# A change to a kernel

A Trainium2 kernel in raw Bass. Each change is traced through the code before it is run; then its result is given, and at the end why.

## The inputs

From the reference program:

~~~python
kernel_name = 'mk_vit_tower_d1_tok_img2048_r4_e84625'
_drawn_inputs = setup_inputs
def setup_inputs(seed: int=0):
    np.random.seed(seed)
    _w = jnp.asarray
    def _rec_inputs():
        import jax
        import jax.numpy as jnp
        _rk = jax.random.key(seed)
        x = -0.00178296 + 0.498989 * jax.random.normal(jax.random.fold_in(_rk, 1), (32, 256, 64, 2), jnp.float32)
        return x
    x = _rec_inputs()
    def _L0_tok_setup():
        import jax, jax.numpy as jnp
        import numpy as np
        H, N, CCH, LLEN = (256, 64, 1, 512)
        key = jax.random.key(seed)
        k1, k2 = jax.random.split(key, 2)
        log_dt = jax.random.uniform(k1, (H,), jnp.float32, float(np.log(0.001)), float(np.log(0.1)))
        C = 0.5 * jax.random.normal(k2, (CCH, H, N, 2), jnp.float32)
        log_w_real = jnp.full((H, N), float(np.log(0.5)), jnp.float32)
        w_imag = jnp.broadcast_to(np.pi * jnp.arange(N, dtype=jnp.float32), (H, N)) + jnp.zeros((H, N), jnp.float32)
        return {'C': C, 'log_dt': log_dt, 'log_w_real': log_w_real, 'w_imag': w_imag, 'L': LLEN}
    _L0_tok_all = _L0_tok_setup()
    _L0_tok_in = {k: v for k, v in _L0_tok_all.items() if k in ('log_dt', 'log_w_real', 'w_imag')}
    del _L0_tok_all
    def _L0_attn_setup():
        import jax, jax.numpy as jnp
        import numpy as np
        key = jax.random.key(seed)
        B, C, N = (8, 64, 512)
        x = jax.random.normal(key, (B, C, N), dtype=jnp.float32)
        return {'x': x}
    _L0_attn_all = _L0_attn_setup()
    _L0_attn_in = {k: v for k, v in _L0_attn_all.items() if k in ()}
    del _L0_attn_all
    def _L0_ffn_setup():
        import jax, jax.numpy as jnp
        import numpy as np
        B, S, D, E, FF, TOPK = (4, 512, 512, 8, 128, 2)
        key = jax.random.key(seed)
        k0, k1, k2, k3, k4 = jax.random.split(key, 5)
        x = jax.random.normal(k0, (B, S, D), dtype=jnp.float32)
        router_w = jax.random.normal(k1, (E, D), dtype=jnp.float32) * 0.02
        w1 = jax.random.normal(k2, (E, D, FF), dtype=jnp.float32) * 0.02
        w2 = jax.random.normal(k3, (E, FF, D), dtype=jnp.float32) * 0.02
        w3 = jax.random.normal(k4, (E, D, FF), dtype=jnp.float32) * 0.02
        return {'x': x, 'router_w': router_w, 'w1': w1, 'w2': w2, 'w3': w3}
    _L0_ffn_all = _L0_ffn_setup()
    _L0_ffn_in = {k: v for k, v in _L0_ffn_all.items() if k in ('router_w', 'w1', 'w2', 'w3')}
    del _L0_ffn_all
    return {'x': x, 'L0_tok_log_dt': _L0_tok_in['log_dt'], 'L0_tok_log_w_real': _L0_tok_in['log_w_real'], 'L0_tok_w_imag': _L0_tok_in['w_imag'], 'L0_ffn_router_w': _L0_ffn_in['router_w'], 'L0_ffn_w1': _L0_ffn_in['w1'], 'L0_ffn_w2': _L0_ffn_in['w2'], 'L0_ffn_w3': _L0_ffn_in['w3']}
def setup_inputs(seed=0):
    import zlib
    import numpy as np
    out = dict(_drawn_inputs(seed))
    spreads = {'L0_tok_log_w_real': (-0.6931471824645996, 0.2)}
    factors = {'L0_ffn_router_w': 3.686, 'L0_ffn_w1': 3.312, 'L0_ffn_w2': 3.242, 'L0_ffn_w3': 3.251}
    for name, (base, spread) in spreads.items():
        noise = np.random.default_rng([zlib.crc32(name.encode()), seed]).standard_normal(out[name].shape)
        drawn = base * np.exp(spread * noise) if base else spread * noise
        out[name] = jnp.asarray(drawn.astype(out[name].dtype))
    for name, factor in factors.items():
        out[name] = (out[name] * factor).astype(out[name].dtype)
    return out
~~~

## The kernel

This version passes the check below. Parts that the changes do not touch are left out, as marked.

~~~python
import math
import concourse.bass as bass
from concourse import mybir
from contextlib import ExitStack
F32 = mybir.dt.float32
BF16 = mybir.dt.bfloat16
F16 = mybir.dt.float16
I32 = mybir.dt.int32
U32 = mybir.dt.uint32
ALU = mybir.AluOpType
ACT = mybir.ActivationFunctionType
AX_X = mybir.AxisListType.X
P = 128
FINE = 128
FINE_LO = 16
EPS = 1e-5
DMA = 16
TURN = 6.2831850
HALF_TURN = 3.1415925
ROUND = 12582912.0
LOG2E = 1.0 / math.log(2.0)
TWO_PI = 2.0 * math.pi
LN2_PARTS = (0.693359375, math.log(2.0) - 0.693359375)
TWO_PI_PARTS = (6.28125, 1.9340515136718750e-3, TWO_PI - 6.28125 - 1.9340515136718750e-3)
TAYLOR = [1.0 / math.factorial(k) for k in range(7, 0, -1)]
HALVINGS = 6
EXPM1_LOW = -32.0
FIRST_UPS = 2
GROUP = 8
class Chain:
    def __init__(self, engine, semaphore, start=0):
        self.engine, self.semaphore, self.start, self.count = engine, semaphore, start, 0
    def step(self, instruction, held=None):
        self.count += 1
        instruction.then_inc(self.semaphore, 1)
        self.engine.wait_ge(self.semaphore, self.start + self.count)
        if held is not None:
            self.engine.sem_inc(held, 1)
def transpose(nc, out, in_, ident, start=True, stop=True):
    return nc.tensor.matmul(out, in_, ident, is_transpose=True, start=start, stop=stop, skip_group_check=True)
def load_c(sp, D, T, g, p, c_here):
    N = D["w_imag"].shape[0]
    for half in range(2):
        for exchanged in range(2):
            sp.dma_start(T["c"][p][half * N:(half + 1) * N, exchanged, :, :],
                         D["c"][half ^ exchanged, :, bass.ds(g * GROUP, GROUP), :]).then_inc(c_here[p], DMA)
def build_tables(nc, D, T, sem, c_here):
    H = D["log_dt"].shape[0]
    N = D["w_imag"].shape[0]
    M = T["coarse_b"].shape[1] + 1
    POWERS = [a0 for a0 in range(FINE_LO)] + [FINE_LO * a1 for a1 in range(FINE // FINE_LO)] \
        + [FINE * m for m in range(1, M)]
    HI0 = FINE_LO
    CO0 = HI0 + FINE // FINE_LO
    ALL = len(POWERS)
    LO_HALF = FINE_LO // 2
    def by_power(table):
        return T[table][:].rearrange("p h a -> p a h")
    log_dt_here = sem("log_dt_here")
    inputs_here = sem("inputs_here")
    consts_set = sem("consts_set")
    pool_chain = sem("pool_chain")
    v_chain = sem("v_chain")
    re_ready = sem("re_ready")
    angle_ready = sem("angle_ready")
    decay_ready = sem("decay_ready")
    lo_turns = sem("lo_turns")
    hi_turns = sem("hi_turns")
    sines_ready = sem("sines_ready")
    waves_ready = sem("waves_ready")
    abs_ready = sem("abs_ready")
    v_known = sem("v_known")
    sin_v_ready = sem("sin_v_ready")
    hi_scaled = sem("hi_scaled")
    with nc.Block() as block:
        @block.sync
        def _(sp):
            sp.dma_start(T["logs"][:, 0:H],
                         D["log_dt"].rearrange("(a h) -> a h", a=1).to_broadcast([P, H])).then_inc(log_dt_here, DMA)
            for half in range(2):
                rows = slice(half * N, (half + 1) * N)
                sp.dma_start(T["w_imag"][rows, :], D["w_imag"][:, :]).then_inc(inputs_here, DMA)
                sp.dma_start(T["decay"][rows, :], D["log_w_real"][:, :]).then_inc(inputs_here, DMA)
            sp.dma_start(T["router_t"][:], D["router_t"].rearrange("(k p) e -> p k e", p=P)).then_inc(inputs_here, DMA)
            for g in range(2):
                load_c(sp, D, T, g, g, c_here)
        @block.gpsimd
        def _(pool):
            G = nc.gpsimd
            chain = Chain(pool, pool_chain)
            chain.step(G.memset(T["ident"][:], 0.0))
            chain.step(G.affine_select(out=T["ident"][:], in_=T["ident"][:], compare_op=ALU.not_equal, fill=1.0,
                                       base=0, pattern=[[-1, P]], channel_multiplier=1))
            chain.step(G.iota(T["ids_int"][:], pattern=[[1, T["expert_ids"].shape[1]]], base=0, channel_multiplier=0))
            G.tensor_copy(T["ident_b"][:], T["ident"][:]).then_inc(consts_set, 1)
            G.tensor_copy(T["ident16"][:], T["ident"][:]).then_inc(consts_set, 1)
            pool.wait_ge(inputs_here, 5 * DMA)
            rest = T["router_t"][:]
            for part in range(3):
                now = T["router_parts"][:, :, part, :]
                chain.step(G.tensor_copy(now, rest))
                if part < 2:
                    chain.step(G.tensor_tensor(rest, rest, now, ALU.subtract))
            G.tensor_copy(T["expert_ids"][:], T["ids_int"][:]).then_inc(consts_set, 1)
            G.memset(T["minus_half"][:], -0.5).then_inc(consts_set, 1)
            G.memset(T["quarter"][:], 0.5 * HALF_TURN).then_inc(consts_set, 1)
            pool.wait_ge(waves_ready, 1)
            hi = slice(HI0, CO0)
            G.tensor_tensor(T["cosine"][:, hi, :], T["cosine"][:, hi, :], T["size"][:, hi, :], ALU.mult)
            G.tensor_tensor(T["frac"][:, hi, :], T["frac"][:, hi, :], T["size"][:, hi, :], ALU.mult).then_inc(hi_scaled, 1)
            co = slice(CO0, ALL)
            G.tensor_tensor(T["coarse_a"], T["cosine"][:, co, :], T["size"][:, co, :], ALU.mult)
            G.tensor_tensor(T["coarse_b"][:], T["frac"][:, co, :], T["size"][:, co, :], ALU.mult)
            def low_cosines(some):
                G.tensor_tensor(by_power("lo_cos")[:, some, :], T["cosine"][:, some, :], T["size"][:, some, :], ALU.mult)
            pool.wait_ge(waves_ready, 2)
            low_cosines(slice(0, LO_HALF))
            pool.wait_ge(hi_scaled, 1)
            pool.wait_ge(v_known, 1)
            for to, v in (("sin_vi", "vi"), ("sin_vr", "vr")):
                G.tensor_tensor(T[to], T["frac"][:, hi, :], T[v][:].unsqueeze(1).to_broadcast([P, CO0 - HI0, H]), ALU.mult)\
                    .then_inc(sin_v_ready, 1)
            low_cosines(slice(LO_HALF, FINE_LO))
        @block.vector
        def _(dve):
            V = nc.vector
            step = Chain(dve, v_chain).step
            def horner(q, r):
                step(V.tensor_scalar(q, r, TAYLOR[0], None, ALU.mult))
                for c in TAYLOR[1:]:
                    step(V.scalar_tensor_tensor(out=q, in0=q, scalar=c, in1=r, op0=ALU.add, op1=ALU.mult))
            V.memset(T["signed_turn"][0:N, :], -TURN).then_inc(consts_set, 1)
            V.memset(T["signed_turn"][N:P, :], TURN).then_inc(consts_set, 1)
            dve.wait_ge(log_dt_here, DMA)
            x, k, r, dt, ki = (T[n][:] for n in ("logs", "k", "r", "dt", "ki"))
# ... lines 136 to 149 left out
            step(V.scalar_tensor_tensor(out=rad, in0=k, scalar=-TWO_PI_PARTS[0], in1=im, op0=ALU.mult, op1=ALU.add))
            for part in TWO_PI_PARTS[1:]:
                step(V.scalar_tensor_tensor(out=rad, in0=k, scalar=-part, in1=rad, op0=ALU.mult, op1=ALU.add))
            step(V.tensor_scalar(turns, rad, 1.0 / TWO_PI, None, ALU.mult))
            dve.wait_ge(decay_ready, 1)
            step(V.scalar_tensor_tensor(out=re, in0=decay, scalar=-1.0, in1=dt, op0=ALU.mult, op1=ALU.mult))
            V.sem_inc(re_ready, 1)
            step(V.tensor_scalar(rad, rad, HALF_TURN, -HALF_TURN, ALU.min, ALU.max))
            V.sem_inc(angle_ready, 1)
            for first, end, done in ((HI0, ALL, hi_turns), (0, HI0, lo_turns)):
                for i in range(first, end):
                    last = V.tensor_scalar(T["whole"][:, i, :], turns, float(POWERS[i]), ROUND, ALU.mult, ALU.add)
                step(last)
                step(V.tensor_scalar(T["whole"][:, first:end, :], T["whole"][:, first:end, :], ROUND, None, ALU.subtract))
                for i in range(first, end):
                    last = V.scalar_tensor_tensor(out=T["frac"][:, i, :], in0=turns, scalar=float(POWERS[i]),
                                                  in1=T["whole"][:, i, :], op0=ALU.mult, op1=ALU.subtract)
                last.then_inc(done, 1)
            y, e = T["y"][:], T["e"][:]
            step(V.tensor_scalar(y, re, EXPM1_LOW, 0.5 ** HALVINGS, ALU.max, ALU.mult))
            horner(e, y)
            for _ in range(HALVINGS):
                step(V.scalar_tensor_tensor(out=e, in0=e, scalar=2.0, in1=e, op0=ALU.add, op1=ALU.mult))
            dve.wait_ge(sines_ready, 1)
            s, sh, er, ei = (T[n][:] for n in ("s", "sh", "er", "ei"))
            step(V.tensor_tensor(sh, sh, sh, ALU.mult))
            step(V.scalar_tensor_tensor(out=er, in0=e, scalar=1.0, in1=sh, op0=ALU.add, op1=ALU.mult))
            step(V.scalar_tensor_tensor(out=er, in0=er, scalar=-2.0, in1=e, op0=ALU.mult, op1=ALU.add))
# ... lines 178 to 181 left out
            step(V.tensor_tensor(d, d, t, ALU.add))
            step(V.reciprocal(d, d))
            step(V.tensor_tensor(gr, ei, wi, ALU.mult))
            step(V.tensor_tensor(t, er, decay, ALU.mult))
            step(V.tensor_tensor(gr, gr, t, ALU.subtract))
            step(V.tensor_tensor(gi, ei, decay, ALU.mult))
            step(V.tensor_tensor(t, er, wi, ALU.mult))
            step(V.tensor_tensor(gi, gi, t, ALU.add))
            lo, hi = slice(0, N), slice(N, P)
            vr, vi = T["vr"], T["vi"]
            step(V.scalar_tensor_tensor(out=vr[lo, :], in0=gr[lo, :], scalar=2.0, in1=d[lo, :], op0=ALU.mult, op1=ALU.mult))
            step(V.scalar_tensor_tensor(out=vi[lo, :], in0=gi[lo, :], scalar=-2.0, in1=d[lo, :], op0=ALU.mult, op1=ALU.mult))
            step(V.scalar_tensor_tensor(out=vr[hi, :], in0=gi[hi, :], scalar=2.0, in1=d[hi, :], op0=ALU.mult, op1=ALU.mult))
            step(V.scalar_tensor_tensor(out=vi[hi, :], in0=gr[hi, :], scalar=2.0, in1=d[hi, :], op0=ALU.mult, op1=ALU.mult))
            V.sem_inc(v_known, 1)
            dve.wait_ge(waves_ready, 2)
            step(V.tensor_tensor(by_power("lo_sin"), T["frac"][:, 0:HI0, :], T["size"][:, 0:HI0, :], ALU.mult))
            dve.wait_ge(hi_scaled, 1)
            co = T["cosine"][:, HI0:CO0, :]
            for to, v in (("hi_a", vr), ("hi_b", vi)):
                step(V.tensor_tensor(T[to], co, v[:].unsqueeze(1).to_broadcast([P, CO0 - HI0, H]), ALU.mult))
            dve.wait_ge(sin_v_ready, 1)
            V.tensor_tensor(T["hi_a"], T["hi_a"], T["sin_vi"], ALU.subtract)
            dve.wait_ge(sin_v_ready, 2)
            V.scalar_tensor_tensor(out=T["hi_b"], in0=T["hi_b"], scalar=-1.0, in1=T["sin_vr"],
                                   op0=ALU.mult, op1=ALU.subtract)
        @block.scalar
        def _(act):
            S = nc.scalar
            act.wait_ge(inputs_here, 5 * DMA)
            S.activation(T["decay"][:], T["decay"][:], ACT.Exp).then_inc(decay_ready, 1)
            act.wait_ge(re_ready, 1)
            for i in range(ALL):
                S.activation(T["size"][:, i, :], T["re"][:], ACT.Exp, scale=float(POWERS[i]))
            act.wait_ge(angle_ready, 1)
            S.activation(T["s"][:], T["rad"][:], ACT.Sin)
            S.activation(T["sh"][:], T["rad"][:], ACT.Sin, scale=0.5).then_inc(sines_ready, 1)
            act.wait_ge(consts_set, 7)
            for n, (turns, part) in enumerate(((hi_turns, slice(HI0, ALL)), (lo_turns, slice(0, HI0)))):
                act.wait_ge(turns, 1)
                S.activation(T["cosine"][:, part, :], T["frac"][:, part, :], ACT.Abs).then_inc(abs_ready, 1)
                act.wait_ge(abs_ready, n + 1)
                S.activation(T["frac"][:, part.start:min(part.stop, CO0), :], T["frac"][:, part.start:min(part.stop, CO0), :], ACT.Sin, scale=TURN)
                if n == 0:
                    S.activation(T["frac"][:, CO0:ALL, :], T["frac"][:, CO0:ALL, :], ACT.Sin,
                                 scale=T["signed_turn"][:, 0:1])
                S.activation(T["cosine"][:, part, :], T["cosine"][:, part, :], ACT.Sin, scale=-TURN,
                             bias=T["quarter"][:, 0:1]).then_inc(waves_ready, 1)
def mix_tokens(nc, D, T, W, PS, sem, c_here):
    H = D["log_dt"].shape[0]
    N = D["w_imag"].shape[0]
    M = T["coarse_b"].shape[1] + 1
    B = D["c"].shape[3]
    GROUPS = H // GROUP
    HALF = GROUP // 2
    A1 = FINE // FINE_LO
    ROWS = 2 * A1 + M - 1
# ... lines 239 to 248 left out
    def c_count(g, p):
        return (g - p) * 2 * DMA + 4 * DMA
    def low(table, q):
        return T[table][:, bass.ds(q * HALF, HALF), :].unsqueeze(2).to_broadcast([P, HALF, A1, FINE_LO])
    def kept_high(q):
        return T["hi_b"][:, :, bass.ds(q * HALF, HALF)].rearrange("p a h -> p h a")\
            .unsqueeze(3).to_broadcast([P, HALF, A1, FINE_LO])
    def stage(p):
        return W["stage"][p][:, 0:ROWS * GROUP].rearrange("p (a h) -> p a h", a=ROWS)
    def staged_high(p, first, s):
        return stage(p)[:, first:first + A1, s * HALF:(s + 1) * HALF].rearrange("p a h -> p h a")\
            .unsqueeze(3).to_broadcast([P, HALF, A1, FINE_LO])
    def staged_coarse(p):
        return stage(p)[:, 2 * A1:ROWS, :].unsqueeze(3).to_broadcast([P, M - 1, GROUP, B])
    def kept_coarse(g):
        return T["coarse_b"][:, :, bass.ds(g * GROUP, GROUP)].unsqueeze(3).to_broadcast([P, M - 1, GROUP, B])
    def over_steps(c):
        return c.unsqueeze(1).to_broadcast([P, M - 1, GROUP, B])
    turned = W["turned"][:, 0:(M - 1) * GROUP * B].rearrange("p (m h b) -> p m h b", m=M - 1, h=GROUP)
    with nc.Block() as block:
        @block.sync
        def _(sp):
            with sp.Fori(1, GROUPS // 2) as i:
                for p in range(2):
                    for readers in (p_first, p_part_ready, c_copied):
                        sp.wait_ge(readers, 2 * i + p - 1)
                    load_c(sp, D, T, 2 * i + p, p, c_here)
        @block.gpsimd
        def _(pool):
            G = nc.gpsimd
            def p_part(g, p, first):
                pool.wait_ge(c_here[p], c_count(g, p))
                if not first:
                    pool.wait_ge(p_ready, g)
                G.tensor_tensor(W["p_part"][:], kept_coarse(g), over_steps(T["c"][p][:, 1, :, :]), ALU.mult)\
                    .then_inc(p_part_ready, 1)
            def q_part(g, first):
                if not first:
                    pool.wait_ge(products_ready, 2 * g - 1)
                G.tensor_tensor(W["q_part"][0][:], kept_high(2 * g), low("lo_sin", 2 * g), ALU.mult)\
                    .then_inc(q_part_ready, 1)
            p_part(0, 0, True)
            q_part(0, True)
            p_part(1, 1, False)
            q_part(1, False)
            p_part(2, 0, False)
            with pool.Fori(1, GROUPS // 2 - 1) as i:
                for p in range(2):
                    q_part(2 * i + p, False)
                    p_part(2 * i + p + 1, 1 - p, False)
            q_part(GROUPS - 2, False)
            p_part(GROUPS - 1, 1, False)
            q_part(GROUPS - 1, False)
        @block.scalar
        def _(act):
            S = nc.scalar
            def put_stage(g, p, first):
                if not first:
                    act.wait_ge(q_part_too, g - 1)
                S.activation(stage(p), T["high"][:, :, bass.ds(g * GROUP, GROUP)], ACT.Copy).then_inc(staged, 1)
            def copy_c(g, p, first):
                act.wait_ge(c_here[p], c_count(g, p))
                if not first:
                    act.wait_ge(products_ready, 2 * (g - 1))
                S.activation(W["p"][p][:, 0, :, :], T["c"][p][:, 0, :, :], ACT.Copy).then_inc(c_copied, 1)
            def store(g, p):
                for s in range(2):
                    q = 2 * g + s
                    act.wait_ge(products_ready, q + 1)
                    S.activation(T["h_t"][:, :, :, bass.ds(q * HALF, HALF)].rearrange("a b m h -> a h m b"),
                                 PS[2 * p + s][:].rearrange("a (h m b) -> a h m b", h=HALF, m=M), ACT.Copy)\
                        .then_inc(products_stored, 1)
            put_stage(0, 0, True)
            put_stage(1, 1, True)
            copy_c(0, 0, True)
            copy_c(1, 1, True)
            with act.Fori(0, GROUPS // 2 - 1) as i:
                for p in range(2):
                    put_stage(2 * i + p + 2, p, False)
                    store(2 * i + p, p)
                    copy_c(2 * i + p + 2, p, False)
            store(GROUPS - 2, 0)
            store(GROUPS - 1, 1)
        @block.vector
        def _(dve):
            V = nc.vector
            def p_start(g, p):
                dve.wait_ge(c_here[p], c_count(g, p))
                dve.wait_ge(staged, g + 1)
                if not (isinstance(g, int) and g == 0):
                    dve.wait_ge(p_ready, g)
                V.tensor_tensor(turned, staged_coarse(p), over_steps(T["c"][p][:, 0, :, :]), ALU.mult)\
                    .then_inc(p_first, 1)
            def group(g, p, first, last):
                def q_start(s):
                    q = 2 * g + s
                    if not first:
                        dve.wait_ge(products_ready, q - 1)
                    V.tensor_tensor(W["q"][s][:], staged_high(p, 0, s), low("lo_cos", q), ALU.mult).then_inc(q_ready, 1)
                def q_part(s):
                    q = 2 * g + s
                    V.tensor_tensor(W["q_part"][s][:], staged_high(p, A1, s), low("lo_sin", q), ALU.mult)\
                        .then_inc(q_part_too, 1)
                def p_end():
                    dve.wait_ge(p_part_ready, g + 1)
                    dve.wait_ge(p_first, g + 1)
                    if not first:
                        dve.wait_ge(products_ready, 2 * g - 2)
                    V.tensor_tensor(W["p"][p][:, 1:M, :, :], turned, W["p_part"][:], ALU.add).then_inc(p_ready, 1)
                p_end()
                q_start(0)
                q_start(1)
                q_part(1)
                if not last:
                    p_start(g + 1, 1 - p)
            p_start(0, 0)
            group(0, 0, True, False)
            group(1, 1, False, False)
            with dve.Fori(1, GROUPS // 2 - 1) as i:
                for p in range(2):
                    group(2 * i + p, p, False, False)
            group(GROUPS - 2, 0, False, False)
            group(GROUPS - 1, 1, False, True)
        @block.tensor
        def _(pe):
            def group(g, p, first):
                pe.wait_ge(c_copied, g + 1)
                pe.wait_ge(p_ready, g + 1)
                for s in range(2):
                    q = 2 * g + s
                    pe.wait_ge(q_ready, q + 1)
                    pe.wait_ge((q_part_ready, q_part_too)[s], g + 1)
                    if not first:
                        pe.wait_ge(products_stored, q - 3)
                    for h in range(HALF):
                        for term in ("q", "q_part"):
                            last = nc.tensor.matmul(PS[2 * p + s][:, h * P:(h + 1) * P],
                                                    W[term][s][:, h, :, :].rearrange("p a1 a0 -> p (a1 a0)"),
                                                    W["p"][p][:, :, s * HALF + h, :],
                                                    start=(term == "q"), stop=(term == "q_part"))
                    last.then_inc(products_ready, 1)
            group(0, 0, True)
            group(1, 1, True)
            with pe.Fori(1, GROUPS // 2) as i:
                for p in range(2):
                    group(2 * i + p, p, False)
def tower(nc, D, T, W, PS, sem, out):
    B = D["c"].shape[3]
    E = D["w1"].shape[0]
    L = D["w1"].shape[1]
    M = L // FINE
    HC = D["log_dt"].shape[0] // P
    LC = L // P
    HALF = E // 2
    A, F, G_BANK, O_BANK = PS[0:2], PS[2:6], PS[6], PS[7]
# ... lines 404 to 448 left out
    def row(b, c):
        return W["rows"][:, bass.ds(b, 1), c, :].rearrange("p o l -> p (o l)")
    def run(engine, step):
        def at(t):
            have = lambda b: b if 0 <= b < B else None
            step(have(t), have(t - 1), have(t - 2), have(t + 1))
# ... lines 455 to 460 left out
    with nc.Block() as block:
        @block.sync
        def _(sp):
            def step(t, u, v, a):
                if a is not None and not (isinstance(a, int) and a == 0):
                    sp.wait_ge(x_turned, HC * a)
                    sp.dma_start(W["h"][:], T["h_t"][:, bass.ds(a, 1), :, :].rearrange("a o m h -> a (o m) h"))\
                        .then_inc(h_here, DMA)
                for b, c in ((v, 0), (v, 1)):
                    if b is not None:
                        sp.wait_ge(result_ready, HC * b + c + 1)
                        sp.dma_start(out[bass.ds(b, 1), c * P:(c + 1) * P, :].rearrange("o p l -> (o p) l"),
                                     row(b, c)).then_inc(stored, DMA)
            run(sp, step)
            sp.wait_ge(stored, DMA * HC * B)
        @block.gpsimd
        def _(pool):
            G = nc.gpsimd
            ups = [(half, w, name, e) for half in range(2) for w, name in enumerate(("w1", "w3")) for e in range(HALF)]
            def load_ups(some):
                for half, w, name, e in some:
                    pool.dma_start(W["up"][:, :, half, w, e * P:(e + 1) * P],
                                   D[name][half * HALF + e, :, :].rearrange("(k p) f -> p k f", p=P))\
                        .then_inc(weights_here, DMA)
            load_ups(ups[:FIRST_UPS])
            def step(t, u, v, a):
                def norm(b, n, c):
                    count = HC * b + c + 1
                    scale = W["scale"][:, n, c:c + 1]
                    pool.wait_ge(moments_ready[n], count)
                    pool.sem_inc(pool_held, 1)
                    G.tensor_scalar(scale, W["moments"][:, n, c, 1:2], EPS, None, ALU.add).then_inc(scale_ready[n], 1)
                    pool.wait_ge(scale_ready[n], 2 * count - 1)
                    G.tensor_tensor(scale, scale, T["minus_half"][:], ALU.pow).then_inc(scale_ready[n], 1)
                    pool.wait_ge(scale_ready[n], 2 * count)
                    pool.sem_inc(pool_held, 1)
                    G.tensor_scalar(W["shift"][:, n, c:c + 1], W["moments"][:, n, c, 0:1], -1.0, scale,
                                    ALU.mult, ALU.mult).then_inc(norm_ready[n], 1)
                if a is not None:
                    for c in range(HC):
                        norm(a, 0, c)
                    for c in range(HC):
                        pool.wait_ge(x_hi_ready, HC * a + c + 1)
                        G.tensor_tensor(W["x_lo"][:, c, :], W["whole"][:, c, :], W["x_hi"][:, c, :], ALU.subtract)\
                            .then_inc(x_lo_ready, 1)
                    if isinstance(a, int) and a == 0:
                        load_ups(ups[FIRST_UPS:])
                        pool.dma_start(W["down"][:], D["w2"].rearrange("e f d -> f e d")).then_inc(weights_here, DMA)
                if t is not None:
                    for c in range(HC):
                        norm(t, 1, c)
                    for c in range(HC):
                        pool.wait_ge(y_hi_ready, HC * t + c + 1)
                        G.tensor_tensor(W["y_lo"][:, c, :], W["whole"][:, c, :], W["y_hi"][:, c, :], ALU.subtract)\
                            .then_inc(y_lo_ready, 1)
            run(pool, step)
        @block.tensor
        def _(pe):
            mm = nc.tensor.matmul
            ident, ident16, ident_b = T["ident"][:], T["ident16"][:], T["ident_b"][:]
            def step(t, u, v, a):
# ... lines 522 to 536 left out
                def turn_probs(i):
                    pe.wait_ge(probs_ready, LC * t + i + 1)
                    if 1 <= i <= 2:
                        pe.wait_ge(p_lo_ready, LC * t + i)
                    for j in range(LC):
                        last = transpose(nc, A[i // 3][:, j * P:(j + 1) * P], W["probs"][:, i, j * P:(j + 1) * P],
                                         ident, start=(j == 0), stop=(j == LC - 1))
                    last.then_inc(probs_turned, 1)
# ... lines 545 to 600 left out
                def up(c, half):
                    if isinstance(u, int) and u == 0:
                        pe.wait_ge(weights_here, DMA * (2 * E + 1))
                        if c == 1:
                            pe.wait_ge(hidden_ready, half + 1)
                    else:
                        pe.wait_ge(hidden_ready, 4 * u + 2 * c + half - 1)
                    for w in range(2):
                        for k in range(LC):
# ... lines 610 to 680 left out
        def _(act):
            S = nc.scalar
            def step(t, u, v, a):
                def exp(i):
                    act.wait_ge(max_ready, LC * t + i + 1)
                    S.activation(W["probs"][:, i, :], A[min(i, 1)][:], ACT.Exp, bias=W["neg_max"][:, i:i + 1],
                                 accum_out=W["row_sum"][:, i:i + 1]).then_inc(exp_ready, 1)
                def copy_yt():
                    act.wait_ge(y_turned, HC * u + 2)
                    S.activation(W["yt"][:, 1, :, :, :], turned16.rearrange("l (n k t) -> l n k t", n=2, k=LC), ACT.Copy)\
                        .then_inc(yt_act, 1)
                def probs_hi(i):
                    act.wait_ge(probs_turned, LC * t + i + 1)
                    S.activation(W["p_hi"][:, :, i * P:(i + 1) * P],
                                 A[i // 3][:].rearrange("j (k i) -> j k i", k=LC), ACT.Copy).then_inc(p_hi_ready, 1)
                def silu(c, half):
                    act.wait_ge(up_ready, 4 * u + 2 * c + half + 1)
                    S.activation(W["silu"][:, half, :], F[2 * half][:], ACT.Silu).then_inc(silu_ready, 1)
                def keep_h(c):
                    act.wait_ge(moments_ready[0], HC * a + c + 1)
                    if isinstance(a, int) and a == 0:
                        act.wait_ge(x_turned, HC)
                    S.activation(row(a, c), A[c][:], ACT.Copy)
                def normalise(n, b, c, source, hi, ready):
                    act.wait_ge(norm_ready[n], HC * b + c + 1)
                    for to in ("whole", hi):
                        last = S.activation(W[to][:, c, :], source, ACT.Identity, bias=W["shift"][:, n, c:c + 1],
                                            scale=W["scale"][:, n, c:c + 1])
                    last.then_inc(ready, 1)
                def gap_exp():
                    act.wait_ge(gap_ready, u + 1)
                    S.activation(W["gap_exp"][:], W["gap"][:], ACT.Exp).then_inc(gap_exp_ready, 1)
                def copy_xt_lo():
                    act.wait_ge(x_lo_turned, a + 1)
                    S.activation(W["xt_lo"][:], A[1][:].bitcast(F16).rearrange("j (c k n) -> j c k n", c=HC, k=LC),
                                 ACT.Copy).then_inc(xt_lo_ready, 1)
                def warm_exp():
                    S.activation(W["warm"][:], T["minus_half"][:], ACT.Exp)
# ... lines 719 to 756 left out
        def _(dve):
            V = nc.vector
            GATE_STEPS = 8
            def step(t, u, v, a):
# ... lines 761 to 771 left out
                def row_max(i):
                    dve.wait_ge(scores_ready, LC * t + i + 1)
                    V.tensor_reduce(W["neg_max"][:, i:i + 1], A[min(i, 1)][:], AX_X, ALU.max, negate=True)\
                        .then_inc(max_ready, 1)
                def divide(i):
                    dve.wait_ge(exp_ready, LC * t + i + 1)
                    V.reciprocal(W["row_inv"][:, i:i + 1], W["row_sum"][:, i:i + 1]).then_inc(att_chain, 1)
                    dve.wait_ge(att_chain, LC * t + i + 1)
                    V.tensor_scalar(W["probs"][:, i, :], W["probs"][:, i, :], W["row_inv"][:, i:i + 1], None, ALU.mult)\
                        .then_inc(probs_ready, 1)
                def probs_lo(i):
                    dve.wait_ge(p_hi_ready, LC * t + i + 1)
                    cols = slice(i * P, (i + 1) * P)
                    V.tensor_tensor(W["p_lo"][:, :, cols], A[i // 3][:].rearrange("j (k i) -> j k i", k=LC),
                                    W["p_hi"][:, :, cols], ALU.subtract).then_inc(p_lo_ready, 1)
                def copy_yt():
                    dve.wait_ge(y_turned, HC * u + 1)
                    V.tensor_copy(W["yt"][:, 0, :, :, :], turned16.rearrange("l (n k t) -> l n k t", n=2, k=LC))\
                        .then_inc(yt_dve, 1)
                def top_two():
                    dve.wait_ge(router_ready, u + 1)
                    V.tensor_reduce(W["logits"][:], O_BANK[:, 0:HC * 3 * E].rearrange("n (c s e) -> n c e s", c=HC, s=3),
                                    AX_X, ALU.add).then_inc(router_read, 1)
                    dve.wait_ge(router_read, u + 1)
                    dve.sem_inc(dve_held, 1)
                    V.max(W["top"][:, 0, :], W["logits"][:, 0, :])
                    gates.step(V.max(W["top"][:, 1, :], W["logits"][:, 1, :]))
                    V.tensor_tensor(W["gap"][:], W["top"][:, :, 1], W["top"][:, :, 0], ALU.subtract).then_inc(gap_ready, 1)
                def top_places():
                    V.max_index(W["index"][:, 0, :], W["top"][:, 0, :], W["logits"][:, 0, :])
                    gates.step(V.max_index(W["index"][:, 1, :], W["top"][:, 1, :], W["logits"][:, 1, :]))
                    gates.step(V.tensor_copy(W["index_f"][:], W["index"][:, :, 0:2]))
                def gate():
# ... lines 805 to 813 left out
                    gates.step(V.tensor_tensor(W["gates"][:], W["picked"][:, 0, :, :], W["picked"][:, 1, :, :], ALU.add))
                def hidden(b, c, half):
                    dve.wait_ge(silu_ready, 4 * b + 2 * c + half + 1)
                    for e in range(HALF):
                        last = V.scalar_tensor_tensor(
# ... lines 819 to 822 left out
                def copy_hidden(b, c):
                    dve.wait_ge(hidden_turned, HC * b + c + 1)
                    V.tensor_copy(W["hidden_t"][:, c, :, :], turned_b.rearrange("f (e n) -> f e n", e=E))\
                        .then_inc(hidden_t_ready, 1)
                def add_context(c):
                    dve.wait_ge(context_ready, HC * t + c + 1)
                    V.tensor_tensor(row(t, c), A[c][:], row(t, c), ALU.add).then_inc(h2_ready, 1)
                def result(b, c):
                    dve.wait_ge(down_ready, HC * b + c + 1)
                    V.tensor_tensor(row(b, c), O_BANK[:], row(b, c), ALU.add).then_inc(result_ready, 1)
                def copy_xt_hi():
                    dve.wait_ge(x_hi_turned, a + 1)
                    V.tensor_copy(W["xt_hi"][:], A[0][:].bitcast(F16).rearrange("j (c k n) -> j c k n", c=HC, k=LC))\
                        .then_inc(xt_hi_ready, 1)
# ... lines 837 to 893 left out
def build(nc, D, out):
    B, H, L = out.shape
    N = D["w_imag"].shape[0]
    E, LD, FF = D["w1"].shape
    M = L // FINE
    HC, LC = H // P, L // P
    assert 2 * N == P and FF == P and LD == L and M * B == P
    with ExitStack() as ctx:
        def sem(name):
            return ctx.enter_context(nc.semaphore(name))
        def tiles(stack, shapes):
            return {n: stack.enter_context(nc.sbuf_tensor(n, shape, dt)) for n, (shape, dt) in shapes.items()}
        T = tiles(ctx, {
            "h_t": ([P, B, M, H], F32),
            "router_t": ([P, LC, E], F32), "router_parts": ([P, LC, 3, E], BF16),
            "ident": ([P, P], F32), "ident_b": ([P, P], BF16), "ident16": ([P, P], F16),
            "expert_ids": ([P, E], F32), "minus_half": ([P, 1], F32),
        })
        with ExitStack() as token_stack:
            HI = FINE // FINE_LO
            T.update(tiles(token_stack, {
                "lo_cos": ([P, H, FINE_LO], F32), "lo_sin": ([P, H, FINE_LO], F32),
                "high": ([P, 2 * HI + M - 1, H], F32), "coarse_b": ([P, M - 1, H], F32), "quarter": ([P, 1], F32),
                "signed_turn": ([P, 1], F32),
            }))
            T["hi_a"] = T["high"][:, 0:HI, :]
            T["hi_b"] = T["high"][:, HI:2 * HI, :]
            T["coarse_a"] = T["high"][:, 2 * HI:2 * HI + M - 1, :]
            T["c"] = [token_stack.enter_context(nc.sbuf_tensor(f"c_{p}", [P, 2, GROUP, B], F32)) for p in range(2)]
            c_here = [sem(f"c_here{p}") for p in range(2)]
            flat = T["h_t"][:].rearrange("a b m h -> a (b m h)")
            at = 0
            S = dict(T)
            for n in ("logs", "k", "r", "dt", "ki", "w_imag", "decay", "re", "im", "rad", "turns", "y", "e", "s", "sh",
                      "er", "ei", "d", "t", "gr", "gi", "vr", "vi"):
                S[n] = flat[:, at:at + H]
                at += H
            powers = FINE_LO + HI + M - 1
            for n in ("whole", "frac", "size"):
                S[n] = flat[:, at:at + powers * H].rearrange("p (a h) -> p a h", a=powers)
                at += powers * H
            for n in ("sin_vi", "sin_vr"):
                S[n] = flat[:, at:at + HI * H].rearrange("p (a h) -> p a h", a=HI)
                at += HI * H
            S["cosine"] = S["whole"]
            S["ki"] = S["ki"].bitcast(I32)
            S["ids_int"] = flat[:, at:at + E].bitcast(I32)
            build_tables(nc, D, S, sem, c_here)
            with ExitStack() as work_stack:
                W = {n: [work_stack.enter_context(nc.sbuf_tensor(f"{n}_{p}", shape, F32)) for p in range(2)]
                     for n, shape in (("q", [P, GROUP // 2, HI, FINE_LO]), ("q_part", [P, GROUP // 2, HI, FINE_LO]),
                                      ("p", [P, M, GROUP, B]))}
                W["p_part"] = work_stack.enter_context(nc.sbuf_tensor("p_part", [P, M - 1, GROUP, B], F32))
                with ExitStack() as mix_psum:
                    PS = [mix_psum.enter_context(nc.psum_tensor(f"mix{i}", [P, 512], F32)) for i in range(4)]
                    W["stage"] = [mix_psum.enter_context(nc.psum_tensor(f"stage{i}", [P, 512], F32)) for i in range(2)]
                    W["turned"] = mix_psum.enter_context(nc.psum_tensor("turned", [P, 1024], F32))
                    mix_tokens(nc, D, T, W, PS, sem, c_here)
        PS = [ctx.enter_context(nc.psum_tensor(f"bank{i}", [P, 512], F32)) for i in range(8)]
        with ExitStack() as tower_stack:
            W = tiles(tower_stack, {
# ... lines 955 to 970 left out
_OUT = (32, 256, 512)
def kernel(**inputs):
# ... lines 973 to 987 left out
    D = {n: nc.dram_tensor(f"in_{n}", a.shape, _mybir.dt.from_np(a.dtype), kind="ExternalInput").ap()
         for n, a in laid.items()}
    out = nc.dram_tensor("out_0", _OUT, _mybir.dt.float32, kind="ExternalOutput").ap()
# ... lines 991 to 994 left out
~~~

## The check

Each version is built for the chip and then run in the instruction-level simulator with its race detector on. The run must end, and the outputs must be finite and agree with the reference within bounds. A version can fail by a data race, a semaphore race, a deadlock, NaN or inf, wrong values, a read of memory that it has not written, or a refusal by the build. The simulator fills memory that was never written with NaN and refuses most reads of bytes that still belong to an earlier tile. The race detector takes semaphore waits and drains, with what follows from them, as order. Queue order serves between TensorE's matmuls and transposes, except in the row-tile case below; on another engine it does not order a compute instruction's write after an earlier compute instruction's read, whatever the distance. It also counts as data races, when nothing orders them, two engines on one PSUM bank and 32-partition quadrant, reads included; two matmuls from different row tiles of one tiling mode into one bank and quadrant; and two Pool instructions in which different Q7 cores both read or both write the same 16 partitions, the cores being counted from each operand's start partition. A wait on an engine's compute instruction covers its earlier compute instructions. Most reads of SBUF or PSUM bytes last written under another tensor's name are refused, padding included.

## Change 1, to the kernel above

~~~diff
--- before.py
+++ after.py
@@ -48,12 +48,13 @@
     H = D["log_dt"].shape[0]
     N = D["w_imag"].shape[0]
     M = T["coarse_b"].shape[1] + 1
-    POWERS = [a0 for a0 in range(FINE_LO)] + [FINE_LO * a1 for a1 in range(FINE // FINE_LO)] \
+    DOUBLINGS = (FINE // FINE_LO).bit_length() - 1
+    POWERS = [a0 for a0 in range(FINE_LO)] + [FINE_LO << j for j in range(DOUBLINGS)] \
         + [FINE * m for m in range(1, M)]
     HI0 = FINE_LO
-    CO0 = HI0 + FINE // FINE_LO
+    CO0 = HI0 + DOUBLINGS
     ALL = len(POWERS)
-    LO_HALF = FINE_LO // 2
+    LO_HALVES = (slice(1, FINE_LO // 2), slice(FINE_LO // 2, FINE_LO))
     def by_power(table):
         return T[table][:].rearrange("p h a -> p a h")
     log_dt_here = sem("log_dt_here")
@@ -66,12 +67,14 @@
     decay_ready = sem("decay_ready")
     lo_turns = sem("lo_turns")
     hi_turns = sem("hi_turns")
+    lo_whole = sem("lo_whole")
     sines_ready = sem("sines_ready")
-    waves_ready = sem("waves_ready")
+    hi_cos_ready = sem("hi_cos_ready")
+    hi_sin_ready = sem("hi_sin_ready")
+    lo_cos_ready = sem("lo_cos_ready")
+    lo_sin_ready = sem("lo_sin_ready")
     abs_ready = sem("abs_ready")
-    v_known = sem("v_known")
-    sin_v_ready = sem("sin_v_ready")
-    hi_scaled = sem("hi_scaled")
+    first_half = sem("first_half")
     with nc.Block() as block:
         @block.sync
         def _(sp):
@@ -104,23 +107,15 @@
             G.tensor_copy(T["expert_ids"][:], T["ids_int"][:]).then_inc(consts_set, 1)
             G.memset(T["minus_half"][:], -0.5).then_inc(consts_set, 1)
             G.memset(T["quarter"][:], 0.5 * HALF_TURN).then_inc(consts_set, 1)
-            pool.wait_ge(waves_ready, 1)
-            hi = slice(HI0, CO0)
-            G.tensor_tensor(T["cosine"][:, hi, :], T["cosine"][:, hi, :], T["size"][:, hi, :], ALU.mult)
-            G.tensor_tensor(T["frac"][:, hi, :], T["frac"][:, hi, :], T["size"][:, hi, :], ALU.mult).then_inc(hi_scaled, 1)
+            G.memset(T["round"][:], ROUND).then_inc(consts_set, 1)
+            G.memset(by_power("lo_cos")[:, 0, :], 1.0)
+            G.memset(by_power("lo_sin")[:, 0, :], 0.0)
+            for n, some in enumerate(LO_HALVES):
+                pool.wait_ge(lo_cos_ready, n + 1)
+                G.tensor_tensor(by_power("lo_cos")[:, some, :], T["cosine"][:, some, :], T["size"][:, some, :], ALU.mult)
             co = slice(CO0, ALL)
             G.tensor_tensor(T["coarse_a"], T["cosine"][:, co, :], T["size"][:, co, :], ALU.mult)
             G.tensor_tensor(T["coarse_b"][:], T["frac"][:, co, :], T["size"][:, co, :], ALU.mult)
-            def low_cosines(some):
-                G.tensor_tensor(by_power("lo_cos")[:, some, :], T["cosine"][:, some, :], T["size"][:, some, :], ALU.mult)
-            pool.wait_ge(waves_ready, 2)
-            low_cosines(slice(0, LO_HALF))
-            pool.wait_ge(hi_scaled, 1)
-            pool.wait_ge(v_known, 1)
-            for to, v in (("sin_vi", "vi"), ("sin_vr", "vr")):
-                G.tensor_tensor(T[to], T["frac"][:, hi, :], T[v][:].unsqueeze(1).to_broadcast([P, CO0 - HI0, H]), ALU.mult)\
-                    .then_inc(sin_v_ready, 1)
-            low_cosines(slice(LO_HALF, FINE_LO))
         @block.vector
         def _(dve):
             V = nc.vector
@@ -156,15 +151,16 @@
             V.sem_inc(re_ready, 1)
             step(V.tensor_scalar(rad, rad, HALF_TURN, -HALF_TURN, ALU.min, ALU.max))
             V.sem_inc(angle_ready, 1)
-            for first, end, done in ((HI0, ALL, hi_turns), (0, HI0, lo_turns)):
-                for i in range(first, end):
-                    last = V.tensor_scalar(T["whole"][:, i, :], turns, float(POWERS[i]), ROUND, ALU.mult, ALU.add)
-                step(last)
-                step(V.tensor_scalar(T["whole"][:, first:end, :], T["whole"][:, first:end, :], ROUND, None, ALU.subtract))
-                for i in range(first, end):
+            def fractions(some, done):
+                step(V.tensor_scalar(T["whole"][:, some, :], T["whole"][:, some, :], ROUND, None, ALU.subtract))
+                for i in range(some.start, some.stop):
                     last = V.scalar_tensor_tensor(out=T["frac"][:, i, :], in0=turns, scalar=float(POWERS[i]),
                                                   in1=T["whole"][:, i, :], op0=ALU.mult, op1=ALU.subtract)
                 last.then_inc(done, 1)
+            for i in range(HI0, ALL):
+                last = V.tensor_scalar(T["whole"][:, i, :], turns, float(POWERS[i]), ROUND, ALU.mult, ALU.add)
+            step(last)
+            fractions(slice(HI0, ALL), hi_turns)
             y, e = T["y"][:], T["e"][:]
             step(V.tensor_scalar(y, re, EXPM1_LOW, 0.5 ** HALVINGS, ALU.max, ALU.mult))
             horner(e, y)
@@ -188,45 +184,71 @@
             step(V.tensor_tensor(t, er, wi, ALU.mult))
             step(V.tensor_tensor(gi, gi, t, ALU.add))
             lo, hi = slice(0, N), slice(N, P)
-            vr, vi = T["vr"], T["vi"]
-            step(V.scalar_tensor_tensor(out=vr[lo, :], in0=gr[lo, :], scalar=2.0, in1=d[lo, :], op0=ALU.mult, op1=ALU.mult))
-            step(V.scalar_tensor_tensor(out=vi[lo, :], in0=gi[lo, :], scalar=-2.0, in1=d[lo, :], op0=ALU.mult, op1=ALU.mult))
-            step(V.scalar_tensor_tensor(out=vr[hi, :], in0=gi[hi, :], scalar=2.0, in1=d[hi, :], op0=ALU.mult, op1=ALU.mult))
-            step(V.scalar_tensor_tensor(out=vi[hi, :], in0=gr[hi, :], scalar=2.0, in1=d[hi, :], op0=ALU.mult, op1=ALU.mult))
-            V.sem_inc(v_known, 1)
-            dve.wait_ge(waves_ready, 2)
-            step(V.tensor_tensor(by_power("lo_sin"), T["frac"][:, 0:HI0, :], T["size"][:, 0:HI0, :], ALU.mult))
-            dve.wait_ge(hi_scaled, 1)
-            co = T["cosine"][:, HI0:CO0, :]
-            for to, v in (("hi_a", vr), ("hi_b", vi)):
-                step(V.tensor_tensor(T[to], co, v[:].unsqueeze(1).to_broadcast([P, CO0 - HI0, H]), ALU.mult))
-            dve.wait_ge(sin_v_ready, 1)
-            V.tensor_tensor(T["hi_a"], T["hi_a"], T["sin_vi"], ALU.subtract)
-            dve.wait_ge(sin_v_ready, 2)
-            V.scalar_tensor_tensor(out=T["hi_b"], in0=T["hi_b"], scalar=-1.0, in1=T["sin_vr"],
-                                   op0=ALU.mult, op1=ALU.subtract)
+            xa, xb = T["x_re"], T["x_im"]
+            step(V.scalar_tensor_tensor(out=xa[lo, 0, :], in0=gr[lo, :], scalar=2.0, in1=d[lo, :], op0=ALU.mult, op1=ALU.mult))
+            step(V.scalar_tensor_tensor(out=xb[lo, 0, :], in0=gi[lo, :], scalar=2.0, in1=d[lo, :], op0=ALU.mult, op1=ALU.mult))
+            step(V.scalar_tensor_tensor(out=xa[hi, 0, :], in0=gi[hi, :], scalar=2.0, in1=d[hi, :], op0=ALU.mult, op1=ALU.mult))
+            step(V.scalar_tensor_tensor(out=xb[hi, 0, :], in0=gr[hi, :], scalar=-2.0, in1=d[hi, :], op0=ALU.mult, op1=ALU.mult))
+            for n, some in enumerate(LO_HALVES):
+                dve.wait_ge(lo_whole, n + 1)
+                fractions(some, lo_turns)
+            twos = slice(HI0, CO0)
+            dve.wait_ge(hi_cos_ready, 1)
+            step(V.tensor_tensor(T["turn_cos"], T["cosine"][:, twos, :], T["size"][:, twos, :], ALU.mult))
+            dve.wait_ge(hi_sin_ready, 1)
+            step(V.tensor_tensor(T["turn_sin"], T["frac"][:, twos, :], T["size"][:, twos, :], ALU.mult))
+            for j in range(DOUBLINGS):
+                k = 1 << j
+                cos = T["turn_cos"][:, j:j + 1, :].to_broadcast([P, k, H])
+                sin = T["turn_sin"][:, j:j + 1, :].to_broadcast([P, k, H])
+                was, now = slice(0, k), slice(k, 2 * k)
+                more_re, more_im = T["more_re"][:, was, :], T["more_im"][:, was, :]
+                step(V.tensor_tensor(xa[:, now, :], xa[:, was, :], cos, ALU.mult))
+                step(V.tensor_tensor(more_re, xb[:, was, :], sin, ALU.mult))
+                step(V.tensor_tensor(xb[:, now, :], xb[:, was, :], cos, ALU.mult))
+                step(V.tensor_tensor(more_im, xa[:, was, :], sin, ALU.mult))
+                last = j == DOUBLINGS - 1
+                to_re, to_im = (T["hi_a"], T["hi_b"]) if last else (xa, xb)
+                step(V.tensor_tensor(to_re[:, now, :], xa[:, now, :], more_re, ALU.add))
+                step(V.tensor_tensor(to_im[:, now, :], xb[:, now, :], more_im, ALU.subtract))
+            V.sem_inc(first_half, 1)
+            for n, some in enumerate(LO_HALVES):
+                dve.wait_ge(lo_sin_ready, n + 1)
+                V.tensor_tensor(by_power("lo_sin")[:, some, :], T["frac"][:, some, :], T["size"][:, some, :], ALU.mult)
         @block.scalar
         def _(act):
             S = nc.scalar
             act.wait_ge(inputs_here, 5 * DMA)
             S.activation(T["decay"][:], T["decay"][:], ACT.Exp).then_inc(decay_ready, 1)
             act.wait_ge(re_ready, 1)
-            for i in range(ALL):
+            for i in range(1, ALL):
                 S.activation(T["size"][:, i, :], T["re"][:], ACT.Exp, scale=float(POWERS[i]))
             act.wait_ge(angle_ready, 1)
             S.activation(T["s"][:], T["rad"][:], ACT.Sin)
             S.activation(T["sh"][:], T["rad"][:], ACT.Sin, scale=0.5).then_inc(sines_ready, 1)
-            act.wait_ge(consts_set, 7)
-            for n, (turns, part) in enumerate(((hi_turns, slice(HI0, ALL)), (lo_turns, slice(0, HI0)))):
-                act.wait_ge(turns, 1)
-                S.activation(T["cosine"][:, part, :], T["frac"][:, part, :], ACT.Abs).then_inc(abs_ready, 1)
+            act.wait_ge(consts_set, 8)
+            for some in LO_HALVES:
+                for i in range(some.start, some.stop):
+                    last = S.activation(T["whole"][:, i, :], T["turns"], ACT.Identity, scale=float(POWERS[i]),
+                                        bias=T["round"][:, 0:1])
+                last.then_inc(lo_whole, 1)
+            waves = [(hi_turns, 1, slice(HI0, ALL), hi_cos_ready, hi_sin_ready)] \
+                + [(lo_turns, n + 1, some, lo_cos_ready, lo_sin_ready) for n, some in enumerate(LO_HALVES)]
+            for n, (turns, count, some, cos_ready, sin_ready) in enumerate(waves):
+                act.wait_ge(turns, count)
+                S.activation(T["cosine"][:, some, :], T["frac"][:, some, :], ACT.Abs).then_inc(abs_ready, 1)
                 act.wait_ge(abs_ready, n + 1)
-                S.activation(T["frac"][:, part.start:min(part.stop, CO0), :], T["frac"][:, part.start:min(part.stop, CO0), :], ACT.Sin, scale=TURN)
                 if n == 0:
                     S.activation(T["frac"][:, CO0:ALL, :], T["frac"][:, CO0:ALL, :], ACT.Sin,
                                  scale=T["signed_turn"][:, 0:1])
-                S.activation(T["cosine"][:, part, :], T["cosine"][:, part, :], ACT.Sin, scale=-TURN,
-                             bias=T["quarter"][:, 0:1]).then_inc(waves_ready, 1)
+                S.activation(T["cosine"][:, some, :], T["cosine"][:, some, :], ACT.Sin, scale=-TURN,
+                             bias=T["quarter"][:, 0:1]).then_inc(cos_ready, 1)
+                plain = slice(some.start, CO0 if n == 0 else some.stop)
+                S.activation(T["frac"][:, plain, :], T["frac"][:, plain, :], ACT.Sin, scale=TURN).then_inc(sin_ready, 1)
+            act.wait_ge(first_half, 1)
+            half = slice(0, 1 << (DOUBLINGS - 1))
+            for to, x in (("hi_a", "x_re"), ("hi_b", "x_im")):
+                S.activation(T[to][:, half, :], T[x][:, half, :], ACT.Copy)
 def mix_tokens(nc, D, T, W, PS, sem, c_here):
     H = D["log_dt"].shape[0]
     N = D["w_imag"].shape[0]
@@ -914,7 +936,7 @@
             T.update(tiles(token_stack, {
                 "lo_cos": ([P, H, FINE_LO], F32), "lo_sin": ([P, H, FINE_LO], F32),
                 "high": ([P, 2 * HI + M - 1, H], F32), "coarse_b": ([P, M - 1, H], F32), "quarter": ([P, 1], F32),
-                "signed_turn": ([P, 1], F32),
+                "signed_turn": ([P, 1], F32), "round": ([P, 1], F32),
             }))
             T["hi_a"] = T["high"][:, 0:HI, :]
             T["hi_b"] = T["high"][:, HI:2 * HI, :]
@@ -925,20 +947,22 @@
             at = 0
             S = dict(T)
             for n in ("logs", "k", "r", "dt", "ki", "w_imag", "decay", "re", "im", "rad", "turns", "y", "e", "s", "sh",
-                      "er", "ei", "d", "t", "gr", "gi", "vr", "vi"):
+                      "er", "ei", "d", "t", "gr", "gi"):
                 S[n] = flat[:, at:at + H]
                 at += H
-            powers = FINE_LO + HI + M - 1
-            for n in ("whole", "frac", "size"):
-                S[n] = flat[:, at:at + powers * H].rearrange("p (a h) -> p a h", a=powers)
-                at += powers * H
-            for n in ("sin_vi", "sin_vr"):
-                S[n] = flat[:, at:at + HI * H].rearrange("p (a h) -> p a h", a=HI)
-                at += HI * H
+            doublings = HI.bit_length() - 1
+            powers = FINE_LO + doublings + M - 1
+            for n, rows in (("whole", powers), ("frac", powers), ("size", powers), ("turn_cos", doublings),
+                            ("turn_sin", doublings), ("more_re", HI // 2), ("more_im", HI // 2)):
+                S[n] = flat[:, at:at + rows * H].rearrange("p (a h) -> p a h", a=rows)
+                at += rows * H
             S["cosine"] = S["whole"]
             S["ki"] = S["ki"].bitcast(I32)
             S["ids_int"] = flat[:, at:at + E].bitcast(I32)
-            build_tables(nc, D, S, sem, c_here)
+            with ExitStack() as table_psum:
+                for n in ("x_re", "x_im"):
+                    S[n] = table_psum.enter_context(nc.psum_tensor(n, [P, HI, H], F32))
+                build_tables(nc, D, S, sem, c_here)
             with ExitStack() as work_stack:
                 W = {n: [work_stack.enter_context(nc.sbuf_tensor(f"{n}_{p}", shape, F32)) for p in range(2)]
                      for n, shape in (("q", [P, GROUP // 2, HI, FINE_LO]), ("q_part", [P, GROUP // 2, HI, FINE_LO]),
~~~

### Trace

1. The diff in order, with H=256, N=64, M=4, HI=8:
- DOUBLINGS = 3. POWERS = 0..15, then 16, 32, 64, then 128, 256, 384. HI0=16, CO0=19, ALL=22. LO_HALVES = rows 1:8 and 8:16.
- Semaphores: `waves_ready`, `v_known`, `sin_v_ready`, `hi_scaled` leave. `lo_whole`, `hi_cos_ready`, `hi_sin_ready`, `lo_cos_ready`, `lo_sin_ready`, `first_half` arrive.
- Pool: memsets of `round` and of row 0 of `lo_cos`/`lo_sin`, low cosines in two halves, then coarse tables.
- Vector: `fractions`, a seed in `x_re`/`x_im`, three doublings, low sines in halves.
- Scalar: exponentials from row 1, `whole` rows 1:16, three waves, copies of the first half of `hi_a`/`hi_b`.
- build: SBUF `round`, a new `flat` layout, PSUM `x_re` and `x_im` of [128, 8, 256] fp32.

2. Does the layout fit? `flat` holds 32·4·256 = 32768 elements. Used: 21 single rows, 66 for whole/frac/size, 6 for turn tables, 8 for more tables = 101 rows = 25856, plus 8 for `ids_int`. It fits without overlap, `cosine` aliasing `whole` on purpose.

3. SBUF bytes per partition at the mixing peak: h_t 131072; router_t 128; router_parts 192; identities 1024; expert_ids 32; minus_half 4; low tables 32768; high 19456; coarse_b 3072; quarter, signed_turn, round 12; c 4096; q and q_part 8192; p 8192; p_part 3072. The sum is 211312 against about 212992 usable. Some 1.6 KiB remain, more than padding the few tiny tensors takes.

4. PSUM: each x tensor is 8·256·4 = 8192 bytes, four banks; together exactly 16 KiB. `table_psum` closes before `mix_psum` opens, and nothing printed holds PSUM earlier. Multi-bank vector operands already occur in `turned` (two banks).

5. Is any dropped row read? `size`, `frac` and `whole` row 0 are unwritten. Readers are LO_HALVES (1:16), `twos` (16:19), `co` (19:22). None takes row 0. The mixing block reads row 0 of the low tables; the Pool memsets supply 1.0 and 0.0, the values of power 0.

6. Do Pool's memset of `lo_sin` row 0 and Vector's product into rows 1:16 race? They are unordered, but `by_power` gives element offsets 16h for row 0 and 16h+a for the others, a≥1. No byte is shared. All Pool operands start at partition 0, so core assignments agree.

7. Constants: Pool increments `consts_set` for ident_b, ident16, expert_ids, minus_half, quarter, round = 6; Vector twice for signed_turn. The total is 8, matching `act.wait_ge(consts_set, 8)`, ahead of the first read of `round`.

8. Low-row handoff. Scalar reads `turns`, which Vector wrote with a step before `re_ready`. It writes rows 1..7, `lo_whole`=1, then rows 8..15, `lo_whole`=2. Vector waits n+1, subtracts ROUND in place with a step, writes frac, and its last instruction raises `lo_turns`. Scalar waits count 1 or 2 before Abs overwrites `cosine`=`whole`. That wait covers Vector's reads of `whole`. In the second trip Vector handles rows 8:16 while Scalar handles 1:8, disjoint.

9. Could the one-rounding affine on Scalar disagree with Vector's rounded product and push a fraction past 0.5? If the true product lies below 2.5, `whole` is 2 and the rounded product is at most 2.5, since 2.5 is representable; the fraction is at most 0.5. Above 2.5 the mirror holds. TURN·0.5 = 3.1415925 stays under pi. Identity on 12582912+n: the Trainium skill's activation tables page says a segment that is itself a cubic is evaluated with only Horner roundings, so an integer in that binade comes back exact.

10. Waves: Abs raises `abs_ready` to 1, 2, 3 and each is waited before in-place Sin on frac or cosine. Wave 0 does frac 19:22, cosine 16:22 (`hi_cos_ready`), frac 16:19 (`hi_sin_ready`). Vector waits on each before `turn_cos` and `turn_sin`. Pool's coarse products follow `lo_cos_ready` ≥ 2, whose increment is later on Scalar than all of wave 0 and all exponentials; a wait covers earlier ones. The removed Pool waits protected products that are gone too.

11. Seed algebra. Old: hi_a = cos·vr − sin·vi, hi_b = −cos·vi − sin·vr. New xb: rows lo +2·gi·d = −vi, rows hi −2·gr·d = −vi. The update re = xa·cos + xb·sin, im = xb·cos − xa·sin gives both. Both partition halves of index 0 are written before j=0, and SBUF inputs gr/gi and d start together (0 or 64).

12. Doublings: j=0, k=1 makes index 1 from power 16; j=1, k=2 makes 2:4 from power 32; j=2, k=4 makes 4:8 from power 64, ending in `hi_a`/`hi_b` 4:8. Index 7 becomes 16+32+64 = 112, correct. Every instruction has one PSUM input (xa or xb) and an SBUF one (cos, sin or more), respecting the PSUM page's limit of one PSUM tensor input; outputs are fp32. Each is stepped, so rewriting `more_re` comes after its reader has finished. Python `k` shadows the table name after its last printed use.

13. Bank conflict? Scalar reads x 0:4 after `first_half`, raised after the last stepped sum. Vector then touches only SBUF (`lo_sin`). Scalar writes hi_a/hi_b 0:4, Vector wrote 4:8.

14. Deadlock? Scalar's `whole` rows need only constants and `angle_ready`. Vector passes `sines_ready`, then `lo_whole`, producing `lo_turns` 1 and 2, before waiting on wave 0, which needs the already raised `hi_turns`. Scalar finishes all waves, then waits `first_half`; Vector reaches it using only wave 0. `lo_sin_ready` precedes that Scalar wait. No cycle. Each new semaphore has one incrementing engine, in order.

15. The final Scalar copies carry no semaphore; their readers are in the next Block. The old last Vector subtract into `hi_a` was likewise read by Scalar after the same Block end. That ordering rests on the Block's closing. Lines 136-149 and 178-181 are left out and not judged.

16. Nothing found fails. The riskiest new access is Scalar's read of `x_re`/`x_im` in PSUM after Vector's doublings, closed by `act.wait_ge(first_half, 1)` after stepped instructions; next is the shared `whole`, closed by `lo_whole` and `lo_turns`. The forecast is a pass, with residual doubt over the exactly full PSUM and the unprinted lines.

Verdict before the run: it passes the check (chance of passing: 87 in 100).

### Result

The version passed the check. It also gave the right result on a Trainium2 chip.

## Why change 1 passed

A near version failed with a data race:

~~~text
PsumBankConflict: PSUM bank conflict (core 0): DVE READ(x_re) and the earlier Activation READ(x_re) both use PSUM bank 0, partitions 0-31, and nothing orders them: the earlier instruction is Activation instruction #50 and engine DVE is only synchronized with Activation instructions through #43.
Prior Instruction I-368 : ACT Activation wait:S[first_quarter]>=1 out=[dt.float32@high_set:[[4864, 128], [1, 1024]]] in=[dt.float32@x_re_set:[[2048, 128], [1, 1024]], 0, 1, 0] func=ActivationFunctionType.Copy 
[cut]
~~~

From that version to this one:

~~~diff
--- before.py
+++ after.py
@@ -75,5 +75,5 @@
     lo_sin_ready = sem("lo_sin_ready")
     abs_ready = sem("abs_ready")
-    first_quarter = sem("first_quarter")
+    first_half = sem("first_half")
     with nc.Block() as block:
         @block.sync
@@ -212,6 +212,5 @@
                 step(V.tensor_tensor(to_re[:, now, :], xa[:, now, :], more_re, ALU.add))
                 step(V.tensor_tensor(to_im[:, now, :], xb[:, now, :], more_im, ALU.subtract))
-                if j == DOUBLINGS - 2:
-                    V.sem_inc(first_quarter, 1)
+            V.sem_inc(first_half, 1)
             for n, some in enumerate(LO_HALVES):
                 dve.wait_ge(lo_sin_ready, n + 1)
@@ -247,8 +246,8 @@
                 plain = slice(some.start, CO0 if n == 0 else some.stop)
                 S.activation(T["frac"][:, plain, :], T["frac"][:, plain, :], ACT.Sin, scale=TURN).then_inc(sin_ready, 1)
-            act.wait_ge(first_quarter, 1)
-            quarter = slice(0, 1 << (DOUBLINGS - 1))
+            act.wait_ge(first_half, 1)
+            half = slice(0, 1 << (DOUBLINGS - 1))
             for to, x in (("hi_a", "x_re"), ("hi_b", "x_im")):
-                S.activation(T[to][:, quarter, :], T[x][:, quarter, :], ACT.Copy)
+                S.activation(T[to][:, half, :], T[x][:, half, :], ACT.Copy)
 def mix_tokens(nc, D, T, W, PS, sem, c_here):
     H = D["log_dt"].shape[0]
~~~

The place most easily broken is Scalar's final copy of `T[x][:, half, :]`. `x_re` is `[P, HI, H]` fp32, so one row is 1024 bytes and rows 0:4 fill banks 0 and 1. The last doubling (j=2, k=4) reads exactly those rows through `xa[:, was, :]` and `xb[:, was, :]`. Two engines must not touch one bank and quadrant unordered, even when both only read. That rule comes from the message and from the Trainium skill's PSUM page, which measured the read-with-read collision on trn2.

Here `V.sem_inc(first_half, 1)` follows the whole loop. Each loop instruction goes through `step`, whose wait holds Vector until that instruction has completed. After the increment Vector works only on SBUF, so `act.wait_ge(first_half, 1)` gives Scalar the banks alone.

The near version raised `first_quarter` at `j == DOUBLINGS - 2`, that is after j=1. Rows 0:4 were final by then, so the values were ready. But Vector's j=2 reads were still to come and waited on nothing from Scalar. The message shows this: `DVE READ(x_re)` against Activation instruction #50, a Copy over 1024 elements, in bank 0, with Vector synchronized only through #43. The near version on a chip: not run.

The trace in hindsight. The forecast was right. Step 13 decided it: the increment comes "after the last stepped sum", and Vector "then touches only SBUF". Step 12 supplied the one-PSUM-input check for each doubling. The last sentence of step 10 is too broad: it holds for Pool's removed waits on `hi_scaled` and `v_known`, while the removed waits on `waves_ready` guarded the coarse and low cosine products, which remain and are now covered by `lo_cos_ready`. The recount agrees: 101 rows or 25856 elements in `flat`, 211312 SBUF bytes, four banks for each x tensor, eight `consts_set` increments, and index 7 = 112. The pass settles the doubt over the exactly full PSUM and the about 1,500 spare SBUF bytes for the build, and the chip's right result supports the Identity rounding of step 9. Step 15 rested on the Block's closing, whose code is not printed, and left the omitted lines unjudged; the pass supports both for this version.

To carry over. When an engine is released early to copy finished values out of PSUM, check that the producing engine no longer reads or writes that bank and quadrant unordered with the copy, not only that it no longer writes those rows.
